# A change to a kernel

A Trainium2 kernel in raw Bass. Each change is traced through the code before it is run; then its result is given, and at the end why.

## The inputs

From the reference program:

~~~python
kernel_name = 'mk_vit_tower_d1_tok_img256_r4_7facf1'
~~~

The reference program's inputs, by name, type and shape:

~~~text
x: float32 [64, 64, 64, 3]
L0_tok_fc0_w: float32 [3, 32]
L0_tok_fc0_b: float32 [32]
L0_tok_sw0: float32 [32, 32, 20, 20]
L0_tok_cw0: float32 [32, 32]
L0_tok_cb0: float32 [32]
L0_tok_sw1: float32 [32, 32, 20, 20]
L0_tok_cw1: float32 [32, 32]
L0_tok_cb1: float32 [32]
L0_tok_sw2: float32 [32, 32, 20, 20]
L0_tok_cw2: float32 [32, 32]
L0_tok_cb2: float32 [32]
L0_tok_sw3: float32 [32, 32, 20, 20]
L0_tok_cw3: float32 [32, 32]
L0_tok_cb3: float32 [32]
L0_tok_fc1_w: float32 [32, 64]
L0_tok_fc1_b: float32 [64]
L0_tok_fc2_w: float32 [64, 1]
L0_tok_fc2_b: float32 [1]
L0_attn_Wq: float32 [64, 64]
L0_attn_bq: float32 [64]
L0_attn_Wk: float32 [64, 64]
L0_attn_bk: float32 [64]
L0_attn_Wv: float32 [64, 64]
L0_attn_bv: float32 [64]
L0_attn_Wo: float32 [64, 64]
L0_attn_bo: float32 [64]
L0_ffn_gate_w: float32 [64, 16]
L0_ffn_gate_b: float32 [16]
L0_ffn_w1: float32 [16, 64, 128]
L0_ffn_b1: float32 [16, 128]
L0_ffn_w2: float32 [16, 128, 64]
L0_ffn_b2: float32 [16, 64]
L0_ffn_gamma: float32 [64]
L0_ffn_beta: float32 [64]
~~~

## The kernel

This version passes the check below. Parts that the changes do not touch are left out, as marked.

~~~python
import numpy as np
import concourse.bass as bass
from concourse import mybir
from contextlib import ExitStack
# ... lines 5 to 10 stand in the diff
SPEC = KHH * MODES * 2
MIXN = 10
MIXS = KHH * MODES // MIXN
MF = MIXN * 2 * GI
F1F = 64
TOK, D, E, F = IMAGES * H, 64, 16, 128
# ... lines 17 to 25 left out
def dft_constants():
    k, w, h = np.arange(MODES), np.arange(W), np.arange(H)
    ang_w = 2 * np.pi * np.outer(w, k) / W
    ang_h = 2 * np.pi * np.outer(h, k) / H
    cw, sw, chh, shh = np.cos(ang_w), np.sin(ang_w), np.cos(ang_h), np.sin(ang_h)
    fh = np.zeros((2, H, 2, 2, KHP))
    ih = np.zeros((2, 2, KHP, 2, H))
    for a in range(2):
        fh[a, :, a, 0, :MODES], fh[a, :, a, 1, :MODES] = chh, -shh
        ih[a, 0, :MODES, a, :], ih[a, 1, :MODES, a, :] = chh.T, -shh.T
    fw = np.zeros((2, 2, WL, MODES, 2))
    iw = np.zeros((2 * MODES, 2, 2, WL))
    twice = np.where(k == 0, 1.0, 2.0)[:, None]
    for a in range(2):
        c, s = cw[a * WL:(a + 1) * WL], sw[a * WL:(a + 1) * WL]
        fw[a, 0, :, :, 0], fw[a, 1, :, :, 0] = c, s
        fw[a, 0, :, :, 1], fw[a, 1, :, :, 1] = -s, c
        iw[0::2, a, 0], iw[1::2, a, 0] = twice * c.T, -twice * s.T
        iw[0::2, a, 1], iw[1::2, a, 1] = twice * s.T, twice * c.T
    iw3 = np.concatenate([iw.reshape(40, 128)] * 3 + [np.zeros((8, 128))])
# ... lines 46 to 52 stand in the diff
    with ExitStack() as ctx:
        def sb(name, shape, dt=f32):
            return ctx.enter_context(nc.sbuf_tensor(name, shape, dt))
        def sem(name):
            return ctx.enter_context(nc.semaphore(name))
        stored_b = sb("stored_b", [128, GI, 1024])
        spec = sb("spec", [128, KHH * MODES, 2, GI])
        mix_slot = [sb(f"mix_slot{u}", [128, MIXN, 128]) for u in range(2)]
        stage_b = [sb(f"stage_b{u}", [128, 8, 128]) for u in range(2)]
        stage_t = sb("stage_t", [128, KHH, 3, 40], f32r)
        pix = sb("pix", [128, 8, C, 4])
        y_sb = sb("y_sb", [128, KHP, C])
        u_sb = sb("u_sb", [128, 8, C, 4])
        tt_sb = sb("tt_sb", [120, MODES, C], f32r)
        inv_w3 = sb("inv_w3", [120, 128], f32r)
        consts = sb("consts", [128, 554])
        fwd_h, inv_h, inv_w = consts[:, 0:128], consts[:, 128:256], consts[0:120, 256:384]
        in_low, in_high = consts[0:120, 552:553], consts[0:120, 553:554]
        ident, fwd_w = consts[:, 384:512], consts[:, 512:552]
# ... lines 72 to 80 stand in the diff
        fc2b_sb = sb("fc2b_sb", [8, 1])
# ... lines 82 to 104 stand in the diff
        block = ctx.enter_context(nc.Block())
        def image_loop(eng, body):
            body(0, None, 0, True, False)
            with eng.Fori(0, (GI - 2) // 2) as p:
# ... lines 109 to 136 stand in the diff
                with sp.Fori(0, steps // 2 - 1) as p:
                    for u in range(2):
                        load_mix(p * 2 + 2 + u, u, g * steps + p * 2 + 1 + u)
                with sp.Fori(0, GI // 2) as p:
                    for u in range(2):
                        m = g * GI + p * 2 + u
                        after(sp, dve_h, m + 1)
                        sp.dma_start(h_dram[ds(m, 1)].rearrange("m (r c) h -> (m r) (c h)", r=8),
                                     h_row[:, u, :]).then_inc(st_h[u], 16)
            for u in range(2):
# ... lines 147 to 157 stand in the diff
                        gp.sem_inc(passed, 1)
                        gp.tensor_copy(stage_b[u][:, :, :].rearrange("p a b -> p (a b)"),
                                       stored_b[:, ds(i, 1), :].rearrange("p a b -> p (a b)")).then_inc(pool_b, 1)
                    stage(0, 0, None)
                    stage(1, 1, None)
                    with gp.Fori(0, GI // 2 - 1) as p:
                        for u in range(2):
                            stage(p * 2 + 2 + u, u, xbase + p * 2 + u + 1)
        @block.tensor
# ... lines 167 to 174 stand in the diff
                for b in range(8):
                    src = pix[:, b, :, :].rearrange("p c w -> p (c w)")
                    last = pe.transpose(t_ps[:, b // 4, (b % 4) * 128:(b % 4 + 1) * 128], src, ident)
                last.then_inc(pe_bt, 1)
            def forward_h(f):
                after(pe, dve_s, f)
                for a in range(2):
                    last = mm(y_ps[:, a, :], fwd_h, a_flat[:, a, :], start=True, stop=True)
                last.then_inc(pe_y, 1)
            def forward_w(f):
                after(pe, dve_y, f + 1)
                y = y_sb[:, :, :].rearrange("p k c -> p (k c)")
                for k in range(KHH):
                    last = mm(s_ps[:, k * 40:(k + 1) * 40], y[:, k * 128:(k + 1) * 128], fwd_w, start=True, stop=True)
                last.then_inc(pe_s, 1)
            def transpose_spec(v, n_before):
                after(pe, dve_t, v + 1)
                after(pe, act_b, n_before)
                pe.sem_inc(passed, 1)
                for k in range(KHH):
                    last = pe.transpose(t_ps[0:120, k // 4, (k % 4) * 128:(k % 4 + 1) * 128],
                                        stage_t[:, k, :, :].rearrange("p a b -> p (a b)").bitcast(f32), ident)
                last.then_inc(pe_tt, 1)
            def inverse_w(v):
                after(pe, dve_tt, v + 1)
                after(pe, dve_u, v)
                t = tt_sb[:, :, :].rearrange("p k o -> p (k o)")
                mm(u_ps[:, 0, :], inv_w3[:, :], t[:, 0:512], start=True, stop=True)
                mm(u_ps[:, 1, 0:128], inv_w3[:, :], t[:, 512:640], start=True, stop=True).then_inc(pe_u, 1)
            def conv_inverse_h(layer, u, v):
                after(pe, pool_b, v + 1)
                after(pe, dve_u, v + 1)
                wc = conv_sb[:, ds(layer, 1), :].rearrange("p a b -> p (a b)")
                uf = u_sb[:, :, :, :].rearrange("p (a b) o w -> p a (b o w)", a=2)
                for a in range(2):
                    mm(x_ps[:, a, :], inv_h, uf[:, a, :], start=True, stop=False, skip_group_check=True)
# ... lines 211 to 229 stand in the diff
                        done = gl * (MIXS // 2) + p
                        pe.wait_ge(ld_mix[u], done * 16 + 16)
                        after(pe, (dve_mix, act_mix)[u], done)
                        for m in range(MIXN):
                            src = spec[:, ds((p * 2 + u) * MIXN + m, 1), :, :].rearrange("p a r i -> p (a r i)")
                            for k in range(2):
                                o = dst[k][0:64].rearrange("p a b -> p (a b)")[:, m * 2 * GI:(m + 1) * 2 * GI]
                                last = mm(o, mix_slot[u][:, m, k * 64:(k + 1) * 64], src, start=True, stop=True)
                        last.then_inc(pe_mix, 1)
                done = (gl + 1) * (MIXS // 2)
# ... lines 240 to 282 stand in the diff
                        after(pe, act_g, m * 4 + c - 1)
                    mm(y_ps[:, c % 2, :], fc1_sb[:, c % 2, :], b_last[:, (c // 2) * 512:(c // 2 + 1) * 512],
                       start=True, stop=True).then_inc(pe_fc1, 1)
                def fc2(m, c):
                    after(pe, act_g, m * 4 + c + 1)
                    mm(h_ps, fc2_sb[:, c, :], g_sb[:, c % 2, :], start=c == 0, stop=c == 3).then_inc(pe_fc2, 1)
                def head(m, n, pixels, between):
                    after(pe, act_b, n + 1)
                    fc1(m, 0)
                    fc1(m, 1)
                    between()
                    after(pe, act_pix, pixels)
                    fc2(m, 0)
                    fc1(m, 2)
                    fc2(m, 1)
                    fc1(m, 3)
# ... lines 299 to 318 stand in the diff
            pix_f = pix[:, :, :, :].rearrange("p a c w -> p (a c w)")
            x_f = x_ps.rearrange("p a b -> p (a b)")
            t_f = t_ps.rearrange("p a b -> p (a b)")
            def to_pixels(n, func):
                after(act, pe_x, n + 1)
                after(act, pe_bt, n)
                act.activation(pix_f, x_f, func).then_inc(act_pix, 1)
            def store_b(n, dst):
# ... lines 327 to 340 stand in the diff
                        after(act, pe_mix, gl * MIXS + p * 2 + 2)
                        for k, src in enumerate((t_ps, u_ps)):
                            dst = spec[k * 64:(k + 1) * 64, ds((p * 2 + 1) * MIXN, MIXN), :, :].rearrange("p m r i -> p (m r i)")
                            last = act.activation(dst, src[0:64].rearrange("p a b -> p (a b)")[:, 0:MF], ACT.Copy)
                        last.then_inc(act_mix, 1)
# ... lines 346 to 354 stand in the diff
                    for c in range(4):
                        after(act, pe_fc1, m * 4 + c + 1)
# ... lines 357 to 363 stand in the diff
                    store_b(n, b_last)
                image_loop(act, last_pass)
                head(g * GI + GI - 1)
# ... lines 367 to 379 stand in the diff
            dve.wait_ge(inv_w_cut, 2)
            dve.tensor_scalar(low, rest, in_low, None, ALU.mult).then_inc(inv_w_cut, 1)
            dve.wait_ge(inv_w_cut, 3)
            dve.scalar_tensor_tensor(inv_w3[:, :], rounded.bitcast(f32), in_high, low, ALU.mult, ALU.add).then_inc(inv_w_cut, 1)
            dve.wait_ge(inv_w_cut, 4)
            def stage_spec(v, i):
                after(dve, pe_tt, v)
                src = spec[:, :, :, ds(i, 1)].rearrange("p (a k) r c -> p a (k r c)", a=KHH)
                for part in (0, 2):
                    dve.tensor_copy(stage_t[:, :, part, :], src).then_inc(dve_high, 1)
                after(dve, dve_high, 2 * v + 2)
                dve.tensor_tensor(stage_t[:, :, 1, :], src, stage_t[:, :, 0, :].bitcast(f32), ALU.subtract).then_inc(dve_t, 1)
            def copy_tt(v):
                after(dve, pe_tt, v + 1)
                after(dve, pe_u, v)
                dve.tensor_copy(tt_sb[:, :, :].rearrange("p k o -> p (k o)"),
                                t_ps[0:120].rearrange("p a b -> p (a b)")[:, 0:640]).then_inc(dve_tt, 1)
            def turn_u(v, n):
                after(dve, pe_u, v + 1)
                after(dve, pe_x, n)
                src = u_ps.rearrange("p a (k o) -> p o (a k)", o=C)
                dve.transpose(u_sb[:, :, :, :].rearrange("p b o w -> p o b w"), src).then_inc(dve_u, 1)
            def turn_y(f):
                after(dve, pe_y, f + 1)
                after(dve, pe_s, f)
                src = y_ps.rearrange("p a (b c w) -> p c (a b) w", b=4, w=4)
                dve.transpose(y_sb[:, :, :].rearrange("p k c -> p c k"), src).then_inc(dve_y, 1)
            def keep_spec(f, i):
# ... lines 408 to 428 stand in the diff
                        after(dve, pe_mix, gl * MIXS + p * 2 + 1)
                        for k, src in enumerate((x_ps, y_ps)):
                            dst = spec[k * 64:(k + 1) * 64, ds((p * 2) * MIXN, MIXN), :, :].rearrange("p m r i -> p (m r i)")
                            last = dve.tensor_copy(dst, src[0:64].rearrange("p a b -> p (a b)")[:, 0:MF])
                        last.then_inc(dve_mix, 1)
                    after(dve, dve_mix, (gl + 1) * (MIXS // 2))
                    mode0 = spec[0:C, 0, 0, :]
                    dve.tensor_tensor(mode0, mode0, convb_sb[:, ds(layer, 1)].to_broadcast([C, GI]), ALU.add).then_inc(dve_cb, 1)
                    after(dve, dve_cb, gl + 2)
# ... lines 438 to 447 stand in the diff
                            copy_tt(v0 + i + 1)
# ... lines 449 to 463 stand in the diff
                    dve.tensor_scalar(h_row[:, u, :], h_ps, fc2b_sb[:, :], None, ALU.add).then_inc(dve_h, 1)
                def last_pass(i, prev, u, first, last):
# ... lines 466 to 472 stand in the diff
                keep_h(g * GI + GI - 1, (GI - 1) % 2)
def attention_and_experts(nc, h_dram, attn_w, moe_w1, moe_b1, moe_w2, moe_b2, gate_w, gate_b, selector, eye,
                          column_order, ln_gb, out):
    f32, f32r, u32 = mybir.dt.float32, mybir.dt.float32r, mybir.dt.uint32
    ALU, ACT, AX = mybir.AluOpType, mybir.ActivationFunctionType, mybir.AxisListType
    ds = bass.ds
    with ExitStack() as ctx:
        def sb(name, shape, dt=f32):
            return ctx.enter_context(nc.sbuf_tensor(name, shape, dt))
        def sem(name):
            return ctx.enter_context(nc.semaphore(name))
# ... lines 484 to 521 left out
        ident = sb("ident", [128, 128])
# ... lines 523 to 537 left out
        ld_attn, ld_moe, ld_tok = sem("ld_attn"), sem("ld_moe"), sem("ld_tok")
        st_out = sem("st_out")
        weights_cut, tail_init = sem("weights_cut"), sem("tail_init")
        t_pe, t_act, t_dve = sem("t_pe"), sem("t_act"), sem("t_dve")
        up_done, relu_done, gated_done = sem("up_done"), sem("relu_done"), sem("gated_done")
        high_done, low_done, down_done = sem("high_done"), sem("low_done"), sem("down_done")
        counted = [st_out]
        tail_passed = sem("tail_passed")
# ... lines 546 to 554 left out
        def _(sp):
            for s in counted:
                sp.sem_inc(s, 1)
            def load(c):
                sp.dma_start(h_in[:, :].rearrange("w (b h) -> w b h", h=H),
                             h_dram[ds(c * (CH // H), CH // H)].rearrange("b w h -> w b h")).then_inc(ld_tok, 16)
            out_rows = out.rearrange("b h w -> (b h) w").rearrange("(c t p) w -> c p t w", t=CT, p=128)
            load(0)
            for dst, src in ((ident[:, :], eye), (order[:, :], column_order), (attn_sb[:, :], attn_w),
                             (gb_sb[:, :, :], ln_gb.rearrange("(o a) d -> o a d", o=1).to_broadcast([128, 2, D]))):
                sp.dma_start(dst, src).then_inc(ld_attn, 16)
            for dst, src in moe_loads:
                sp.dma_start(whole(dst), src).then_inc(ld_moe, 16)
            def store(c):
                sp.wait_ge(t_dve, STEPS["dve"] * (c + 1))
                sp.dma_start(out_rows[ds(c, 1)].rearrange("c p t w -> p (c t) w"), tok_o[:, :, :]).then_inc(st_out, 16)
            with sp.Fori(0, TOK // CH - 1) as c:
                sp.wait_ge(t_pe, c * STEPS["pe"] + 1)
# ... lines 573 to 575 left out
            sp.wait_ge(st_out, 1 + 16 * (TOK // CH))
        @block.gpsimd
        def _(gp):
            gp.iota(iota_u[:, :], pattern=[[1, E]], base=0, channel_multiplier=0).then_inc(tail_init, 1)
            gp.wait_ge(ld_moe, 16 * NMOE)
            gp.tensor_copy(whole(sel), whole(sel_raw)).then_inc(weights_cut, 1)
            gp.tensor_copy(b2_hl[:, 0, :], b2_raw[:, :]).then_inc(weights_cut, 1)
            gp.tensor_copy(whole(w1_h), whole(w1_raw)).then_inc(weights_cut, 1)
            gp.tensor_copy(w2_hl[:, :, 0, :], w2_raw[:, :, :]).then_inc(weights_cut, 1)
            gp.wait_ge(weights_cut, 4)
            gp.tensor_tensor(b2_hl[:, 1, :], b2_raw[:, :], b2_hl[:, 0, :].bitcast(f32), ALU.subtract).then_inc(weights_cut, 1)
            gp.tensor_tensor(whole(w1_l), whole(w1_raw), whole(w1_h).bitcast(f32), ALU.subtract).then_inc(weights_cut, 1)
# ... lines 588 to 590 left out
        def _(pe):
            mm = pe.matmul
            pe.wait_ge(ld_attn, 16 * NATTN)
            pe.wait_ge(tail_init, 4)
            with pe.Fori(0, TOK // CH) as c:
# ... lines 596 to 601 left out
                pe.sem_inc(tail_passed, 1)
# ... lines 603 to 607 left out
                pe.sem_inc(tail_passed, 1)
# ... lines 609 to 623 left out
                pe.sem_inc(tail_passed, 1)
# ... lines 625 to 661 left out
                def up(k):
# ... lines 663 to 672 left out
                    mm(bank[:, GATE_BANK[k % 3], :], sel[:, e, :], gate_t[:, toks], start=True, stop=True).then_inc(up_done, 1)
                def down(k):
# ... lines 675 to 683 left out
                    mm(z, w2, gated_l[k % 3][:, :], start=False, stop=e == E - 1).then_inc(down_done, 1)
# ... lines 685 to 696 left out
        def _(act):
            act.wait_ge(ld_moe, 16 * NMOE)
            with act.Fori(0, TOK // CH) as c:
# ... lines 700 to 708 left out
                act.activation(whole(tok_h), bank[:, 4, :], ACT.Copy).then_inc(t_act, 1)
                root("var1")
                when(t_pe, 2, npe)
                act.activation(xt[0:D, :], two(0, D), ACT.Copy).then_inc(t_act, 1)
                when(t_pe, 3, npe)
                act.activation(q_t[:, :], two(2, D), ACT.Copy).then_inc(t_act, 1)
                when(t_pe, 5, npe)
                act.activation(v_sb[:, :, :].rearrange("p (b t) d -> p b (t d)", b=2), bank[:, 6:8, 0:4 * 66],
                               ACT.Copy).then_inc(t_act, 1)
                when(t_dve, PLACE["sub"], nd)
                act.activation(whole(score), whole(score), ACT.Exp, scale=float(D) ** -0.5).then_inc(t_act, 1)
                when(t_pe, 7, npe)
                act.activation(whole(prob_t), two(2, 128), ACT.Copy).then_inc(t_act, 1)
                root("var2")
                when(t_pe, 10, npe)
                act.activation(x_hl[:, :], two(0, 128), ACT.Copy).then_inc(t_act, 1)
# ... lines 725 to 727 left out
                act.activation(gate_t[:, :], two(4, 2 * E), ACT.Copy).then_inc(t_act, 1)
# ... lines 729 to 734 left out
                def high(k):
# ... lines 736 to 738 left out
                    act.activation(gated_h[k % 3][:, :], gated[k % 3][:, :], ACT.Copy).then_inc(high_done, 1)
# ... lines 740 to 746 left out
                act.activation(z_sb[:, :], two(4, 128), ACT.Copy).then_inc(t_act, 1)
                root("var3")
        @block.vector
        def _(dve):
# ... lines 751 to 757 left out
            with dve.Fori(0, TOK // CH) as c:
                nd, npe, na, steps = STEPS["dve"], STEPS["pe"], STEPS["act"], EXPERT_STEPS
                count = [0]
                def step(ins, name=None, alone=False, settle=True):
# ... lines 762 to 767 left out
                    if alone:
                        dve.sem_inc(tail_passed, 1)
# ... lines 770 to 840 left out
                def low(k):
# ... lines 842 to 861 left out
def kernel(**inputs):
    import numpy as _np
    import concourse.bacc as _bacc
    from concourse import mybir as _mybir
    from concourse.bass_utils import run_bass_kernel_spmd as _run
    a = {k: _np.asarray(v) for k, v in inputs.items()}
# ... lines 868 to 874 stand in the diff
        sw = a[f"{tok}sw{l}"].reshape(C, C, KHH, 4, MODES)
        for q in range(4):
            mix[l, :, :, q, :, q, :] = sw[:, :, :, q, :].transpose(2, 3, 0, 1)
            conv[:, q, l, :, q] = a[f"{tok}cw{l}"].T
    mix = mix.reshape(LAYERS * MIXS, MIXN, 128, 128).transpose(0, 2, 1, 3).reshape(LAYERS * MIXS, 128, MIXN * 128)
    convb = _np.stack([a[f"{tok}cb{l}"] for l in range(LAYERS)], 1)
    fc0 = _np.zeros((97, 8, C, 4), f)
# ... lines 882 to 887 stand in the diff
            fc1[:, 2 * j + q, j, q, :] = a[tok + "fc1_w"]
    fc1b = _np.concatenate([a[tok + "fc1_b"]] * 2).reshape(128, 1)
    fc2 = _np.zeros((2, F1F, 4, 4, 2), f)
    for q in range(2):
        for c in range(4):
            fc2[q, :, c, c, q] = a[tok + "fc2_w"][:, 0]
    def below(w, b):
        return _np.concatenate([w, b.reshape(1, -1)], 0)
    wq, bq, wk, bk = a[at + "Wq"], a[at + "bq"], a[at + "Wk"], a[at + "bk"]
    attn = _np.concatenate([below(wq.T, bq), below(wk.T, bk), below(a[at + "Wv"].T, a[at + "bv"]),
                            below(wq[0:1].T, bq[0:1]), below(wk[0:1].T, bk[0:1]),
                            below(a[at + "Wo"].T, a[at + "bo"])], 1)
    w1 = a[ff + "w1"].transpose(1, 0, 2).reshape(D, E * F)
# ... lines 901 to 908 stand in the diff
        "gate_b": a[ff + "gate_b"].reshape(1, E), "selector": sel, "eye": _np.eye(128, dtype=f),
        "column_order": _np.eye(D, dtype=f).reshape(2, 2, 4, 4, D).transpose(1, 3, 2, 0, 4).reshape(D, D),
        "ln_gb": _np.stack([a[ff + "gamma"], a[ff + "beta"]]),
    }
    nc = _bacc.Bacc("TRN2", target_bir_lowering=False, num_devices=1)
    feed, args = {}, []
    for name, v in arrays.items():
        v = _np.ascontiguousarray(v)
        feed[f"in_{name}"] = v
# ... lines 918 to 924 stand in the diff
~~~

## The check

Each version is built for the chip and then run in the instruction-level simulator with its race detector on. The run must end, and the outputs must be finite and agree with the reference within bounds. A version can fail by a data race, a semaphore race, a deadlock, NaN or inf, wrong values, a read of memory that it has not written, or a refusal by the build. The simulator fills memory that was never written with NaN and refuses most reads of bytes that still belong to an earlier tile.

## Change 1, to the kernel above

~~~diff
--- before.py
+++ after.py
@@ -5,6 +5,8 @@
 IMAGES, H, W, C, MODES, LAYERS = 64, 64, 64, 32, 20, 4
 GROUPS = 2
 GI = IMAGES // GROUPS
+Q = 4
+QUADS = GI // Q
 WL = W // 2
 KH4, KHH = 4, MODES // 4
 KHP = 32
@@ -46,7 +48,7 @@
     row = np.arange(128)[:, None]
     parts = [fh.reshape(128, 128), ih.reshape(128, 128), iw3, np.eye(128), fw.reshape(128, 40), row // 40 == 2, row // 40 < 2]
     return (np.concatenate(parts, 1) * np.array([0.125] * 384 + [1.0] * 128 + [0.125] * 40 + [1.0] * 2)).astype(np.float32)
-def token_tower(nc, x, dft, mix_w, conv_w, conv_b, fc0_w, fc1_w, fc1_b, fc2_w, fc2_b, h_dram):
+def token_tower(nc, x_rows, x_cols, dft, mix_w, conv_w, conv_b, fc0_w, fc0_spec, fc1_w, fc1_b, fc2_w, fc2_b, h_dram):
     f32, f32r = mybir.dt.float32, mybir.dt.float32r
     ALU, ACT, AX = mybir.AluOpType, mybir.ActivationFunctionType, mybir.AxisListType
     ds = bass.ds
@@ -72,9 +74,6 @@
         conv_sb = sb("conv_sb", [128, LAYERS, 128])
         convb_raw = sb("convb_raw", [C, LAYERS])
         convb_sb = sb("convb_sb", [C, LAYERS])
-        x_in = [sb(f"x_in{u}", [128, 96]) for u in range(2)]
-        xt_sb = sb("xt_sb", [97, 128])
-        fc0_sb = sb("fc0_sb", [97, 1024])
         fc1_sb = sb("fc1_sb", [128, 2, 128])
         fc1b_sb = sb("fc1b_sb", [128, 1])
         fc2_sb = sb("fc2_sb", [128, 4, 8])
@@ -82,23 +81,35 @@
         h_row = sb("h_row", [8, 2, 512])
         b_last = y_sb[:, :, :].rearrange("p a b -> p (a b)")
         g_sb = sb("g_sb", [128, 2, 512])
+        stage_f = [s[:, :, :].rearrange("p a b -> p (a b)") for s in stage_b]
+        x_a = [s[:, 0:Q * 96] for s in stage_f]
+        x_b = [s[0:97, 512:1024] for s in stage_f]
+        fc0_sb = pix[0:97, :, :, :].rearrange("p a b c -> p (a b c)")
+        lift_sb = u_sb[0:97, :, :, :].rearrange("p a b c -> p (a b c)")
+        y_f = y_sb[:, :, :].rearrange("p a b -> p (a b)")
+        yx_sb = y_f[:, 0:KHP * 3 * Q]
+        sx_sb = y_f[0:97, 512:512 + 3 * 40]
         ps = ctx.enter_context(nc.psum_tensor("ps", [128, 8, 512], f32))
         x_ps, y_ps, u_ps, t_ps = ps[:, 0:2], ps[:, 2:4], ps[:, 4:6], ps[:, 6:8]
         s_ps = ps[:, 2, 0:SPEC]
+        yx_ps, sx_ps = ps[:, 2, 0:Q * 96], ps[:, 3, 0:3 * 40]
         h_ps = ps[0:8, 0, :]
         ld_const = sem("ld_const")
         init_done, inv_w_cut = sem("init_done"), sem("inv_w_cut")
         ld_x = [sem(f"ld_x{u}") for u in range(2)]
         ld_mix = [sem(f"ld_mix{u}") for u in range(2)]
-        pe_xt, pe_x, pe_bt, pe_y, pe_s = sem("pe_xt"), sem("pe_x"), sem("pe_bt"), sem("pe_y"), sem("pe_s")
+        pe_x, pe_bt, pe_y, pe_s = sem("pe_x"), sem("pe_bt"), sem("pe_y"), sem("pe_s")
         pe_tt, pe_u, pe_mix, pe_fc1, pe_fc2 = sem("pe_tt"), sem("pe_u"), sem("pe_mix"), sem("pe_fc1"), sem("pe_fc2")
         act_pix, act_b, act_mix, act_g = sem("act_pix"), sem("act_b"), sem("act_mix"), sem("act_g")
-        dve_xt, dve_tt, dve_u, dve_y = sem("dve_xt"), sem("dve_tt"), sem("dve_u"), sem("dve_y")
+        dve_tt, dve_u, dve_y = sem("dve_tt"), sem("dve_u"), sem("dve_y")
         dve_s, dve_mix, dve_cb, dve_h = sem("dve_s"), sem("dve_mix"), sem("dve_cb"), sem("dve_h")
+        ld_lift = sem("ld_lift")
+        pe_yx, pe_sx, pe_lift, pe_b0 = sem("pe_yx"), sem("pe_sx"), sem("pe_lift"), sem("pe_b0")
+        dve_yx, dve_sx, dve_lift, dve_bias, act_b0 = sem("dve_yx"), sem("dve_sx"), sem("dve_lift"), sem("dve_bias"), sem("act_b0")
         pool_b, dve_high, dve_t = sem("pool_b"), sem("dve_high"), sem("dve_t")
         st_h = [sem(f"st_h{u}") for u in range(2)]
-        counted = [pe_xt, pe_x, pe_bt, pe_y, pe_s, pe_tt, pe_u, pe_mix, pe_fc1, pe_fc2, act_pix, act_b, act_mix, act_g,
-                   dve_xt, dve_tt, dve_u, dve_y, dve_s, dve_mix, dve_cb, dve_h, pool_b, dve_high, dve_t, *st_h]
+        counted = [pe_yx, pe_sx, pe_lift, pe_b0, dve_yx, dve_sx, dve_lift, act_b0, pe_x, pe_bt, pe_y, pe_s, pe_tt, pe_u, pe_mix, pe_fc1, pe_fc2, act_pix, act_b, act_mix, act_g,
+                   dve_tt, dve_u, dve_y, dve_s, dve_mix, dve_cb, dve_h, pool_b, dve_high, dve_t, *st_h]
         passed = sem("passed")
         def after(eng, s, n):
             eng.wait_ge(s, n + 1)
@@ -109,28 +120,34 @@
                 for k in range(2):
                     body(p * 2 + (1 + k), p * 2 + k, (1 + k) % 2, False, False)
             body(GI - 1, GI - 2, (GI - 1) % 2, False, True)
-        NCONST = 9
+        NCONST = 7
         @block.sync
         def _(sp):
             for s in counted:
                 sp.sem_inc(s, 1)
-            for dst, src in ((consts[:, :], dft), (fc0_sb[:, :], fc0_w), (conv_sb[:, :, :], conv_w),
+            for dst, src in ((consts[:, :], dft), (conv_sb[:, :, :], conv_w),
                              (convb_raw[:, :], conv_b), (fc1_sb[:, :, :], fc1_w), (fc1b_sb[:, :], fc1_b),
                              (fc2_sb[:, :, :], fc2_w), (fc2b_sb[:, :], fc2_b.to_broadcast([8, 1]))):
                 sp.dma_start(dst, src).then_inc(ld_const, 16)
-            def load_x(g, i, u, free):
-                after(sp, pe_xt, free)
-                sp.dma_start(x_in[u][:, :], x[ds(g * GI + i, 1)].rearrange("b p f -> p (b f)")).then_inc(ld_x[u], 16)
+            def load_x(q, u, free):
+                after(sp, pe_lift, free)
+                sp.dma_start(x_a[u], x_rows[ds(q, 1)].rearrange("q p f -> p (q f)")).then_inc(ld_x[u], 16)
+                sp.dma_start(x_b[u], x_cols[ds(q, 1)].rearrange("q p f -> p (q f)")).then_inc(ld_x[u], 16)
             def load_mix(s, u, free):
                 after(sp, pe_mix, free)
                 sp.dma_start(mix_slot[u][:, :, :].rearrange("p m o -> p (m o)"),
                              mix_w[ds(s, 1)].rearrange("s p f -> p (s f)")).then_inc(ld_mix[u], 16)
             with sp.Fori(0, GROUPS) as g:
-                load_x(g, 0, 0, g * GI)
-                load_x(g, 1, 1, g * GI)
-                with sp.Fori(0, GI // 2 - 1) as p:
+                after(sp, pe_x, g * LAYERS * GI)
+                after(sp, pe_bt, g * LAYERS * GI)
+                q0 = g * QUADS
+                load_x(q0, 0, q0)
+                sp.dma_start(fc0_sb, fc0_w).then_inc(ld_lift, 16)
+                sp.dma_start(lift_sb, fc0_spec).then_inc(ld_lift, 16)
+                load_x(q0 + 1, 1, q0)
+                with sp.Fori(0, QUADS // 2 - 1) as p:
                     for u in range(2):
-                        load_x(g, p * 2 + 2 + u, u, g * GI + p * 2 + u + 1)
+                        load_x(q0 + p * 2 + 2 + u, u, q0 + p * 2 + u + 1)
                 steps = LAYERS * MIXS
                 load_mix(0, 0, g * (steps - 1))
                 load_mix(1, 1, g * steps)
@@ -147,11 +164,11 @@
                 after(sp, st_h[u], 16 * IMAGES // 2)
         @block.gpsimd
         def _(gp):
-            gp.memset(xt_sb[:, :], 1.0).then_inc(init_done, 1)
             with gp.Fori(0, GROUPS) as g:
                 with gp.Fori(0, LAYERS) as layer:
-                    xbase = (g * (LAYERS + 1) + layer + 1) * GI
+                    xbase = (g * LAYERS + layer) * GI
                     after(gp, act_b, xbase)
+                    after(gp, act_b0, (g + 1) * QUADS * 8)
                     def stage(i, u, reads):
                         if reads is not None:
                             after(gp, pe_x, reads)
@@ -167,8 +184,8 @@
         def _(pe):
             mm = pe.matmul
             a_flat = pix[:, :, :, :].rearrange("p (a b) c w -> p a (b c w)", a=2)
-            pe.wait_ge(ld_const, 16 * (NCONST - 1))
-            pe.wait_ge(init_done, 2)
+            pe.wait_ge(ld_const, 16 * NCONST)
+            pe.wait_ge(init_done, 1)
             pe.wait_ge(inv_w_cut, 4)
             def transpose_pixels(n):
                 after(pe, act_pix, n + 1)
@@ -211,19 +228,12 @@
                     for b in range(4):
                         last = mm(x_ps[:, a, b * 128:(b + 1) * 128], stage_b[u][:, a * 4 + b, :], wc, start=False, stop=(b == 3), skip_group_check=True)
                 last.then_inc(pe_x, 1)
-            def transpose_x(m, u, lds, n_before):
-                pe.wait_ge(ld_x[u], lds)
-                after(pe, act_b, n_before)
-                pe.transpose(t_ps[0:96, 0, 0:128], x_in[u][:, :], ident).then_inc(pe_xt, 1)
-            def lift(m):
-                after(pe, dve_xt, m + 1)
-                for a in range(2):
-                    last = mm(x_ps[:, a, :], xt_sb[:, :], fc0_sb[:, a * 512:(a + 1) * 512], start=True, stop=True)
-                last.then_inc(pe_x, 1)
             def mix(g, layer):
                 gl = g * LAYERS + layer
-                after(pe, dve_s, gl * GI + GI)
-                after(pe, act_b, (g * (LAYERS + 1) + layer + 1) * GI)
+                after(pe, dve_s, (g * (LAYERS - 1) + layer) * GI)
+                after(pe, dve_lift, (g + 1) * QUADS)
+                after(pe, act_b, (g * LAYERS + layer) * GI)
+                after(pe, act_b0, (g + 1) * QUADS * 8)
                 pe.sem_inc(passed, 1)
                 with pe.Fori(0, MIXS // 2) as p:
                     for u, dst in ((0, (x_ps, y_ps)), (1, (t_ps, u_ps))):
@@ -240,43 +250,62 @@
                 after(pe, dve_mix, done)
                 after(pe, act_mix, done)
             with pe.Fori(0, GROUPS) as g:
-                nb = g * (LAYERS + 1) * GI
-                transpose_x(g * GI, 0, g * (16 * GI // 2) + 16, nb)
-                def first_pass(i, prev, u, first, last):
-                    m, n, f = g * GI + i, nb + i, g * LAYERS * GI + i
-                    after(pe, act_pix, n)
-                    lift(m)
-                    if not last:
-                        transpose_x(m + 1, 1 - u, g * (16 * GI // 2) + (i + u) * 8 + 16, n)
-                    if not first:
-                        forward_w(f - 1)
-                    if not last:
-                        after(pe, dve_xt, m + 2)
-                    transpose_pixels(n)
-                    forward_h(f)
-                image_loop(pe, first_pass)
-                forward_w(g * LAYERS * GI + GI - 1)
+                after(pe, act_b, g * LAYERS * GI)
+                pe.wait_ge(ld_lift, g * 32 + 32)
+                pe.sem_inc(passed, 1)
+                def quad(q, loads, u):
+                    pe.wait_ge(ld_x[u], loads)
+                    pe.sem_inc(passed, 1)
+                    mm(yx_ps, fwd_h, x_a[u], start=True, stop=True).then_inc(pe_yx, 1)
+                    def fc0(b):
+                        after(pe, act_b0, q * 8 + max(b - 1, 0))
+                        pe.sem_inc(passed, 1)
+                        mm(x_ps[:, b % 2, :], fc0_sb[:, b * 128:(b + 1) * 128], x_b[u], start=True, stop=True).then_inc(pe_b0, 1)
+                    for b in range(4):
+                        fc0(b)
+                    after(pe, dve_yx, q + 1)
+                    after(pe, dve_sx, q)
+                    pe.sem_inc(passed, 1)
+                    for k, kh in enumerate((8, 8, 4)):
+                        last = mm(sx_ps[0:kh * 3 * Q, k * 40:(k + 1) * 40], yx_sb[:, k * 96:k * 96 + kh * 3 * Q], fwd_w,
+                                  start=True, stop=True, skip_group_check=True)
+                    last.then_inc(pe_sx, 1)
+                    for b in range(4, 8):
+                        fc0(b)
+                    after(pe, dve_sx, q + 1)
+                    after(pe, dve_lift, q)
+                    pe.sem_inc(passed, 1)
+                    for i in range(Q):
+                        for k in range(KHH):
+                            rows = (97, 96, 48)[k // 2]
+                            o = (i % 2) * SPEC + k * 40
+                            last = mm(t_ps[:, i // 2, o:o + 40], lift_sb[0:rows, ((k % 2) * Q + i) * 128:((k % 2) * Q + i + 1) * 128],
+                                      sx_sb[0:rows, (k // 2) * 40:(k // 2 + 1) * 40], start=True, stop=True, skip_group_check=True)
+                    last.then_inc(pe_lift, 1)
+                with pe.Fori(0, QUADS // 2) as p:
+                    for u in range(2):
+                        quad(g * QUADS + p * 2 + u, (g * (QUADS // 2) + p) * 32 + 32, u)
                 with pe.Fori(0, LAYERS - 1) as layer:
                     mix(g, layer)
-                    v0, n0, f0 = (g * LAYERS + layer) * GI, nb + (layer + 1) * GI, (g * LAYERS + layer + 1) * GI
-                    transpose_spec(v0, n0)
+                    v0, f0 = (g * LAYERS + layer) * GI, (g * (LAYERS - 1) + layer) * GI
+                    transpose_spec(v0, v0)
                     inverse_w(v0)
                     def layer_pass(i, prev, u, first, last):
-                        v, n, f = v0 + i, n0 + i, f0 + i
+                        v, f = v0 + i, f0 + i
                         conv_inverse_h(layer, u, v)
                         if not last:
-                            transpose_spec(v + 1, n)
+                            transpose_spec(v + 1, v)
                         if not first:
                             forward_w(f - 1)
                         if not last:
                             inverse_w(v + 1)
-                        transpose_pixels(n)
+                        transpose_pixels(v)
                         forward_h(f)
                     image_loop(pe, layer_pass)
                     forward_w(f0 + GI - 1)
                 mix(g, LAYERS - 1)
-                v0, n0 = (g * LAYERS + LAYERS - 1) * GI, nb + LAYERS * GI
-                transpose_spec(v0, n0)
+                v0 = (g * LAYERS + LAYERS - 1) * GI
+                transpose_spec(v0, v0)
                 inverse_w(v0)
                 def fc1(m, c):
                     if c >= 2:
@@ -299,20 +328,20 @@
                     fc2(m, 2)
                     fc2(m, 3)
                 def last_pass(i, prev, u, first, last):
-                    v, n = v0 + i, n0 + i
+                    v = v0 + i
                     after(pe, dve_h, g * GI + (0 if prev is None else prev))
                     conv_inverse_h(LAYERS - 1, u, v)
                     if not last:
-                        transpose_spec(v + 1, n)
+                        transpose_spec(v + 1, v)
                     next_w = (lambda: None) if last else (lambda: inverse_w(v + 1))
                     if first:
                         next_w()
                     else:
-                        head(g * GI + prev, n0 + prev, n + 1, next_w)
-                    transpose_pixels(n)
+                        head(g * GI + prev, v0 + prev, v + 1, next_w)
+                    transpose_pixels(v)
                 image_loop(pe, last_pass)
                 after(pe, dve_h, g * GI + GI - 1)
-                head(g * GI + GI - 1, n0 + GI - 1, n0 + GI, lambda: None)
+                head(g * GI + GI - 1, v0 + GI - 1, v0 + GI, lambda: None)
                 after(pe, dve_h, g * GI + GI)
         @block.scalar
         def _(act):
@@ -327,14 +356,13 @@
                 after(act, pe_bt, n + 1)
                 act.activation(dst, t_f, ACT.Copy).then_inc(act_b, 1)
             with act.Fori(0, GROUPS) as g:
-                nb = g * (LAYERS + 1) * GI
                 def stored(i):
                     return stored_b[:, ds(i, 1), :].rearrange("p a b -> p (a b)")
-                def first_pass(i, prev, u, first, last):
-                    after(act, pe_y, g * LAYERS * GI + i)
-                    to_pixels(nb + i, ACT.Copy)
-                    store_b(nb + i, stored(i))
-                image_loop(act, first_pass)
+                with act.Fori(0, QUADS) as q:
+                    for b in range(8):
+                        after(act, pe_b0, (g * QUADS + q) * 8 + b + 1)
+                        act.activation(stored_b[:, ds(q * Q, Q), b * 128:(b + 1) * 128],
+                                       x_ps[:, b % 2, :].rearrange("p (i f) -> p i f", i=Q), ACT.Copy).then_inc(act_b0, 1)
                 def mix_evac(layer):
                     with act.Fori(0, MIXS // 2) as p:
                         gl = g * LAYERS + layer
@@ -346,9 +374,9 @@
                 with act.Fori(0, LAYERS - 1) as layer:
                     mix_evac(layer)
                     def layer_pass(i, prev, u, first, last):
-                        after(act, pe_y, (g * LAYERS + layer + 1) * GI + i)
-                        to_pixels(nb + (layer + 1) * GI + i, ACT.Gelu)
-                        store_b(nb + (layer + 1) * GI + i, stored(i))
+                        after(act, pe_y, (g * (LAYERS - 1) + layer) * GI + i)
+                        to_pixels((g * LAYERS + layer) * GI + i, ACT.Gelu)
+                        store_b((g * LAYERS + layer) * GI + i, stored(i))
                     image_loop(act, layer_pass)
                 mix_evac(LAYERS - 1)
                 def head(m):
@@ -357,7 +385,7 @@
                         after(act, pe_fc2, m * 4 + c - 1 if c >= 2 else m * 4)
                         act.activation(g_sb[:, c % 2, :], y_ps[:, c % 2, :], ACT.Gelu, bias=fc1b_sb[:, :]).then_inc(act_g, 1)
                 def last_pass(i, prev, u, first, last):
-                    n, m = nb + LAYERS * GI + i, g * GI + i
+                    n = (g * LAYERS + LAYERS - 1) * GI + i
                     to_pixels(n, ACT.Gelu)
                     if not first:
                         head(g * GI + prev)
@@ -367,13 +395,12 @@
         @block.vector
         def _(dve):
             dve.memset(u_ps, 0.0).then_inc(init_done, 1)
-            dve.wait_ge(ld_const, 16 * (NCONST - 1))
+            dve.wait_ge(ld_const, 16 * NCONST)
             dve.tensor_scalar(convb_sb[:, :], convb_raw[:, :], float(H * W) ** 0.5, None, ALU.mult).then_inc(dve_cb, 1)
             after(dve, dve_cb, 1)
-            dve.wait_ge(init_done, 2)
-            rounded = y_sb[0:120, :, :].rearrange("p a b -> p (a b)")[:, 0:128].bitcast(f32r)
-            rest, low = u_sb[0:120, 0, 0:32, :], u_sb[0:120, 1, 0:32, :]
-            rest, low = rest.rearrange("p a b -> p (a b)"), low.rearrange("p a b -> p (a b)")
+            dve.wait_ge(init_done, 1)
+            rounded, rest, low = (spec[0:120, 2 * k:2 * k + 2, :, :].rearrange("p a b c -> p (a b c)") for k in range(3))
+            rounded = rounded.bitcast(f32r)
             dve.tensor_copy(rounded, inv_w).then_inc(inv_w_cut, 1)
             dve.wait_ge(inv_w_cut, 1)
             dve.tensor_tensor(rest, inv_w, rounded.bitcast(f32), ALU.subtract).then_inc(inv_w_cut, 1)
@@ -408,21 +435,27 @@
                 after(dve, pe_s, f + 1)
                 dve.tensor_copy(spec[:, :, :, ds(i, 1)].rearrange("p a b c -> p (a b c)"), s_ps).then_inc(dve_s, 1)
             with dve.Fori(0, GROUPS) as g:
-                nb = g * (LAYERS + 1) * GI
-                def copy_xt(m, n):
-                    after(dve, pe_xt, m + 1)
-                    after(dve, pe_x, n)
-                    dve.tensor_copy(xt_sb[0:96, :], t_ps[0:96, 0, 0:128]).then_inc(dve_xt, 1)
-                copy_xt(g * GI, nb)
-                def first_pass(i, prev, u, first, last):
-                    m, f = g * GI + i, g * LAYERS * GI + i
-                    if not last:
-                        copy_xt(m + 1, nb + i + 1)
-                    if not first:
-                        keep_spec(f - 1, i - 1)
-                    turn_y(f)
-                image_loop(dve, first_pass)
-                keep_spec(g * LAYERS * GI + GI - 1, GI - 1)
+                dve.memset(sx_sb[96:97, :], 0.0).then_inc(dve_bias, 1)
+                dve.wait_ge(dve_bias, g * 2 + 1)
+                dve.memset(sx_sb[96:97, 0:1], float(H * W) ** 0.5).then_inc(dve_bias, 1)
+                dve.wait_ge(dve_bias, g * 2 + 2)
+                dve.sem_inc(passed, 1)
+                with dve.Fori(0, QUADS) as p:
+                    q = g * QUADS + p
+                    after(dve, pe_yx, q + 1)
+                    after(dve, pe_sx, q)
+                    dve.transpose(yx_sb.rearrange("p (k m) -> p m k", k=KHP),
+                                  yx_ps.rearrange("p (m w) -> p m w", w=WL)).then_inc(dve_yx, 1)
+                    after(dve, pe_sx, q + 1)
+                    after(dve, pe_lift, q)
+                    dve.tensor_copy(sx_sb[0:96, 0:80], sx_ps[0:96, 0:80])
+                    dve.tensor_copy(sx_sb[0:48, 80:120], sx_ps[0:48, 80:120]).then_inc(dve_sx, 1)
+                    after(dve, pe_lift, q + 1)
+                    for j in range(2):
+                        last = dve.tensor_copy(
+                            spec[:, :, :, ds(p * Q + j * 2, 2)].rearrange("p a b i -> p (a b) i"),
+                            t_ps[:, j, 0:2 * SPEC].rearrange("p (i m) -> p m i", i=2))
+                    last.then_inc(dve_lift, 1)
                 def mix_evac(layer):
                     gl = g * LAYERS + layer
                     with dve.Fori(0, MIXS // 2) as p:
@@ -438,10 +471,10 @@
                     after(dve, act_mix, (gl + 1) * (MIXS // 2))
                 with dve.Fori(0, LAYERS - 1) as layer:
                     mix_evac(layer)
-                    v0, n0, f0 = (g * LAYERS + layer) * GI, nb + (layer + 1) * GI, (g * LAYERS + layer + 1) * GI
+                    v0, f0 = (g * LAYERS + layer) * GI, (g * (LAYERS - 1) + layer) * GI
                     stage_spec(v0, 0)
                     copy_tt(v0)
-                    turn_u(v0, n0)
+                    turn_u(v0, v0)
                     def layer_pass(i, prev, u, first, last):
                         if not last:
                             stage_spec(v0 + i + 1, i + 1)
@@ -449,15 +482,15 @@
                         if not first:
                             keep_spec(f0 + i - 1, i - 1)
                         if not last:
-                            turn_u(v0 + i + 1, n0 + i + 1)
+                            turn_u(v0 + i + 1, v0 + i + 1)
                         turn_y(f0 + i)
                     image_loop(dve, layer_pass)
                     keep_spec(f0 + GI - 1, GI - 1)
                 mix_evac(LAYERS - 1)
-                v0, n0 = (g * LAYERS + LAYERS - 1) * GI, nb + LAYERS * GI
+                v0 = (g * LAYERS + LAYERS - 1) * GI
                 stage_spec(v0, 0)
                 copy_tt(v0)
-                turn_u(v0, n0)
+                turn_u(v0, v0)
                 def keep_h(m, u):
                     after(dve, pe_fc2, (m + 1) * 4)
                     after(dve, st_h[u], (m - u) * 8)
@@ -466,7 +499,7 @@
                     if not last:
                         stage_spec(v0 + i + 1, i + 1)
                         copy_tt(v0 + i + 1)
-                        turn_u(v0 + i + 1, n0 + i + 1)
+                        turn_u(v0 + i + 1, v0 + i + 1)
                     if not first:
                         keep_h(g * GI + prev, 1 - u)
                 image_loop(dve, last_pass)
@@ -868,7 +901,10 @@
     f = _np.float32
     tok, at, ff = "L0_tok_", "L0_attn_", "L0_ffn_"
     w4 = _np.arange(4)
-    x = a["x"].reshape(IMAGES, H, 2, WL * 3).transpose(0, 2, 1, 3).reshape(IMAGES, 128, WL * 3)
+    xq = a["x"].reshape(IMAGES // Q, Q, H, 2, WL, 3)
+    x_rows = xq.transpose(0, 3, 2, 1, 5, 4).reshape(IMAGES // Q, 128, Q * 96)
+    x_cols = _np.ones((IMAGES // Q, 97, Q * 128), f)
+    x_cols[:, 0:96] = xq.transpose(0, 4, 5, 1, 3, 2).reshape(IMAGES // Q, 96, Q * 128)
     mix = _np.zeros((LAYERS, KHH, MODES, 4, C, 4, C), f)
     conv = _np.zeros((C, 4, LAYERS, C, 4), f)
     for l in range(LAYERS):
@@ -882,6 +918,12 @@
     for w in range(WL):
         fc0[3 * w:3 * w + 3, w // 4, :, w % 4] = a[tok + "fc0_w"]
     fc0[96] = a[tok + "fc0_b"][None, :, None]
+    fc0s = _np.zeros((97, 2, Q, 4, C), f)
+    for kh in range(8):
+        for i in range(Q):
+            r = (kh * Q + i) * 3
+            fc0s[r:r + 3, kh // 4, i, kh % 4] = a[tok + "fc0_w"]
+    fc0s[96, 0, :, 0] = a[tok + "fc0_b"]
     fc1 = _np.zeros((C, 4, 2, 2, F1F), f)
     for j in range(2):
         for q in range(2):
@@ -901,8 +943,8 @@
     w2 = a[ff + "w2"].transpose(1, 0, 2).reshape(F, E * D)
     sel = _np.tile(_np.eye(E, dtype=f), (2, 1))[:, :, None].repeat(128, 2).reshape(2 * E, E * 128)
     arrays = {
-        "x": x, "dft": dft_constants(), "mix_w": mix, "conv_w": conv.reshape(128, LAYERS, 128), "conv_b": convb,
-        "fc0_w": fc0.reshape(97, 1024), "fc1_w": fc1.reshape(128, 2, 128), "fc1_b": fc1b, "fc2_w": fc2.reshape(128, 4, 8),
+        "x_rows": x_rows, "x_cols": x_cols, "dft": dft_constants(), "mix_w": mix, "conv_w": conv.reshape(128, LAYERS, 128), "conv_b": convb,
+        "fc0_w": fc0.reshape(97, 1024), "fc0_spec": fc0s.reshape(97, 1024), "fc1_w": fc1.reshape(128, 2, 128), "fc1_b": fc1b, "fc2_w": fc2.reshape(128, 4, 8),
         "fc2_b": a[tok + "fc2_b"].reshape(1, 1), "attn_w": attn,
         "moe_w1": _np.concatenate([w1, w1]), "moe_b1": a[ff + "b1"].T, "moe_w2": w2,
         "moe_b2": _np.concatenate([a[ff + "b2"]] * 2), "gate_w": _np.concatenate([a[ff + "gate_w"]] * 2),
@@ -918,7 +960,7 @@
         args.append(nc.dram_tensor(f"in_{name}", v.shape, _mybir.dt.from_np(v.dtype), kind="ExternalInput").ap())
     out = nc.dram_tensor("out_h", (IMAGES, H, W), _mybir.dt.float32, kind="ExternalOutput").ap()
     h_dram = nc.dram_tensor("h_tokens", (IMAGES, H, W), _mybir.dt.float32, kind="Internal").ap()
-    token_tower(nc, *args[:10], h_dram)
-    attention_and_experts(nc, h_dram, *args[10:], out)
+    token_tower(nc, *args[:12], h_dram)
+    attention_and_experts(nc, h_dram, *args[12:], out)
     r = _run(nc, [feed], core_ids=[0])
     return r.results[0]["out_h"]
~~~

### Trace

1. The hunks in order.
   - Constants: `Q = 4`, `QUADS = 8`.
   - Signature: `x_rows`, `x_cols` and `fc0_spec` come in.
   - Buffers: `x_in`, `xt_sb` and `fc0_sb` are dropped. Views over `stage_b`, `pix`, `u_sb` and `y_sb` are added, with `yx_ps` in bank 2 and `sx_ps` in bank 3.
   - Semaphores: `pe_xt` and `dve_xt` go; ten are added.
   - SP: 7 constant loads, quad loads, and two lift loads per group.
   - GpSimd: the memset goes, `xbase` is rebased and an `act_b0` wait is added.
   - PE: `transpose_x`, `lift` and `first_pass` go; `quad` arrives and counts are rebased.
   - ACT: the first pass becomes 8 copies per quad.
   - DVE: scratch moves to `spec`; bias memsets and a quad loop are added; counts are rebased.
   - Host: new layouts, `fc0s` and 12 tower arguments.

2. Start-up counts. The load tuple now lists consts, conv_sb, convb_raw, fc1_sb, fc1b_sb, fc2_sb and fc2b_sb. That is seven, equal to `NCONST = 7`, and PE and DVE wait for 16 * 7. `init_done` loses the GpSimd memset, so only the `u_ps` memset remains, and both waiters now ask for 1. The scratch slices `spec[0:120, 2k:2k+2]` hold 2*2*32 = 128 columns each, match `inv_w`, and are disjoint. DVE waits for `inv_w_cut` 4 before anything overwrites them.

3. Does the quad handshake deadlock? PE at quad q runs yx, fc0 0..3, waits `dve_yx` q+1, runs sx, fc0 4..7, waits `dve_sx` q+1, then lifts. DVE waits `pe_yx` q+1, transposes, waits `pe_sx` q+1, copies, waits `pe_lift` q+1, and evacuates. ACT waits only for `pe_b0`. Every wait is on an earlier step of another engine. The `after` offset of 1 is supplied by `sp.sem_inc(s, 1)` for each member of `counted`, which includes all the counters waited on with `after`. `dve_bias` and `ld_lift` are outside it and use raw `wait_ge`.

4. Loads. Slot u takes two DMAs of 16 each per quad. In group 0, quads 0 and 1 wait 32; the loop's p = 0..2 loads quads 2..7; the last PE wait is (0*4+3)*32+32 = 128 and the first of group 1 is 160. A slot is refilled after `pe_lift` q0+p*2+u+1, which is the lift of the previous quad in that slot, after its `ld_x` wait. So two loads never fill one count together. The Trainium skill warns about exactly that sharing, and here the two DMAs are waited for as a complete pair. `ld_lift` reaches 32 and then 64, each fully consumed before the next pair.

5. PSUM banks in the quad. `fc0(b)` writes bank b%2 after `act_b0` q*8+max(b-1,0). For b=0 and b=1 all earlier quads' copies are done; b=2 needs copy 0; b=3 needs copy 1; b=7 needs copy 6, and copy 5 was the last reader of bank 1. PE therefore writes one bank while ACT reads the other. The next yx write to bank 2 follows PE's `dve_yx` wait of the previous quad. The write to bank 3 waits `dve_sx` q. Banks 6 and 7 wait `dve_lift` q. No two engines meet on a bank, as the skill's PSUM page requires.

6. Bank hand-over to the mixer. `mix` waits `dve_lift` (g+1)*8 and `act_b0` (g+1)*64, so banks 0, 1, 6 and 7 are evacuated, and bank 3 was read before `dve_lift`. For group 1, PE has waited `dve_h` for all 32 images (bank 0 through `h_ps`), `act_g` through `fc2` (`y_ps`), and `act_b` 128 (`t_ps`).

7. Are the aliased SBUF views overwritten while live? `fc0_sb` lies in `pix`: in group 1, SP waits `pe_bt` 128, after every pixel transpose. `lift_sb` lies in `u_sb` and x in `stage_b`: SP waits `pe_x` 128, after every conv read. The other way, GpSimd fills `stage_b` after `act_b0` (g+1)*64, behind the last fc0, and x_a was read earlier on PE. The skill's tensor-engine page gives matmuls program-order completion. ACT first writes `pix` after `pe_x` v+1, and DVE first writes `u_sb` after `pe_u`; both come behind all quads.

8. `y_sb` holds `yx_sb` at columns 0:384 and `sx_sb` at 512:632. `b_last` covers them in the last pass. DVE's memset in group 1 follows `keep_h(g * GI + GI - 1, ...)`, which waits for the final `pe_fc2`, and all fc1 reads precede that on PE. The two overlapping memsets are separated by the waits for 1 then 2 (3 then 4 in group 1). Row 96 is rewritten each group, so old `b_last` data cannot leak in.

9. Is every `sx_sb` byte read also written? The lift reads rows 0:97 of columns 0:40, 0:96 of 40:80 and 0:48 of 80:120. The copies write 0:96 of 0:80 and 0:48 of 80:120; row 96 comes from the memset. The sx matmuls write 96, 96 and 48 rows. The first of the two copies carries no increment, which raises whether `dve_sx` covers it. The skill states that VectorE is strict FIFO, and the increment on the second reports the later completion. The skill also warns that VectorE's drain is no data-visibility fence for a dependent read; however, PE waits on the second copy's completion, not on issue. `dve_lift` on the second of two copies stands likewise.

10. Algebra of the spectrum path. x_rows columns are (i, f, w), so m = 3i+f. The transpose of each 32x32 block leaves partitions (a, re/im, w), matching `fwd_w`. Columns are kh*12+m, so block k starts at 96k, and rows are (kh*4+i)*3+f, matching `fc0s`. For group k=4, kh 16..19 are local 0..3, giving 48 rows. The bias needs 4096/64 = 64 at mode 0 real, equal to `float(H * W) ** 0.5`, and only `fc0s[96, 0, :, 0]` is non-zero.

11. PSUM columns are (i%2)*200+k*40, at most 400 of 512. DVE reads them as (m, i) and writes spec's (200, 2). Every lift matmul has start and stop and accumulates nothing, so clearing the bank's bits does no harm. The last quad, p=7, writes images 28..31.

12. Pixel path. x_cols rows are 3w+f with row 96 of ones; `fc0` puts column block b at w//4. The output [(c,w4), (i,a,h)] copied to `stored_b[:, q*4:q*4+4, b*128:...]` has the old transposed layout. Group 1's writes follow all GpSimd reads through `pool_b`, conv and `pe_b0`.

13. Rebased counts. `pe_x`, `pe_bt`, `act_pix` and `act_b` now grow 4*32 per group, and n becomes v everywhere. `pe_y`, `pe_s` and `dve_s` grow 3*32 per group, and f0 = (g*3+layer)*32. Checks: mix layer 3 of group 0 waits `dve_s` 96; group 1 layer 0 waits `dve_s` 96 and `act_b` 128. ACT before `pix` of image i waits `pe_y` f, the previous forward_h. All match.

14. Legality. Matmuls have K = 97, 128 or 48 from partition 0 and widths up to 512 fp32. The memset starts at partition 96. GpSimd touches no PSUM. SBUF use shrinks. The 12 arrays follow the signature's order. SP issues three waits before a DMA; they are separate wait instructions, and nothing printed caps them.

15. No fault was found. The riskiest access is the reuse of `stage_b`, `pix` and `u_sb` by the second group's DMAs, closed by `after(sp, pe_x, g * LAYERS * GI)` and its `pe_bt` partner. The forecast is that the version passes.

Verdict before the run: it passes the check (chance of passing: 82 in 100).

### Result

The version passed the check.

## Why change 1 passed

A near version failed with a data race:

~~~text
RaceCondition: Single-core race (core 0)
WRITE(u_sb) without proper synchronization with prior op WRITE(u_sb) that updates ld_lift to 32, but this WRITE only waited on ld_lift >= 0. The prior op is SDMA packets on HWDGE queue of SP (qSPDynamicHW) engines 0 (#10 on engine 0).
Prior Instruction I-121 :  SP DMACopy out=[dt.float32@u_sb_set:[[1024, 97], [1, 1024]]] in=[dt.float32@in_fc0_spec_set:[[1024, 97], [1, 1024]]] queue=qSPDynamicHW mode=Copy oob_is_err=True cce_op=AluOpType.bypass single_packet=False ant_dge_precooked=True  update:S[ld_lift]+=16
[cut]
~~~

From that version to this one:

~~~diff
--- before.py
+++ after.py
@@ -400,7 +400,6 @@
             after(dve, dve_cb, 1)
             dve.wait_ge(init_done, 1)
-            rounded = y_sb[0:120, :, :].rearrange("p a b -> p (a b)")[:, 0:128].bitcast(f32r)
-            rest, low = u_sb[0:120, 0, 0:32, :], u_sb[0:120, 1, 0:32, :]
-            rest, low = rest.rearrange("p a b -> p (a b)"), low.rearrange("p a b -> p (a b)")
+            rounded, rest, low = (spec[0:120, 2 * k:2 * k + 2, :, :].rearrange("p a b c -> p (a b c)") for k in range(3))
+            rounded = rounded.bitcast(f32r)
             dve.tensor_copy(rounded, inv_w).then_inc(inv_w_cut, 1)
             dve.wait_ge(inv_w_cut, 1)
~~~

The easiest place to break is start-up. `lift_sb` is a view of `u_sb`, and SP fills it with `sp.dma_start(lift_sb, fc0_spec).then_inc(ld_lift, 16)`. In group 0 the waits before it, `after(sp, pe_x, g * LAYERS * GI)` and `after(sp, pe_bt, ...)`, ask only for 1, which SP's own `sem_inc` supplies, and `load_x` asks no more. So that DMA may land while DVE is still cutting `inv_w`.

The near version kept `rest` and `low` in `u_sb`. Its message reports a WRITE to `u_sb` that waited on `ld_lift >= 0` against I-121, the `fc0_spec` DMA that brings `ld_lift` to 32. The cut message does not print the second instruction; likely it is the subtract into `rest` or the multiply into `low`.

Here the line `rounded, rest, low = (spec[0:120, 2 * k:2 * k + 2, :, :]...` moves the scratch to `spec`. No DMA writes `spec`. DVE waits for `inv_w_cut` 4 before its quad loop writes it, and PE also waits for 4 before any matmul.

The rule comes from the message and the code: two writes of the same bytes, one by a DMA of SP and one by DVE, need a wait between them. The old `u_sb` scratch was safe because no DMA targeted `u_sb` then.

The trace in hindsight. The forecast was right. Step 2 decided it, with the scratch in `spec`, disjoint and finished behind `inv_w_cut` 4; it did not name the start-up DMA into `u_sb` that the move avoids. Step 7 tested the aliases from group 1 and for DVE's first `u_sb` write after `pe_u`, not the group 0 start-up.

Step 3 holds for the quad loop that it traces: PE's `after(pe, dve_sx, q)` and DVE's `after(dve, pe_lift, q)`, which it does not list, also wait on earlier steps.

Step 5 is false in "b=7 needs copy 6": `q * 8 + max(b - 1, 0)` asks there for six copies, 0 to 5, and copy 5 is the last reader of bank 1, so the conclusion stands. Step 14's list of K leaves out 96, which the lift matmuls have for k = 2 and 3.

Step 9's doubt about the uncounted first copy is settled for the simulator; on the chip, not run.

To carry over. When a DMA gains a destination that aliases an existing buffer, check the start-up scratch uses of that buffer too, and what the DMA's first-trip waits really demand.
